# A change to a kernel

A Trainium2 kernel in raw Bass. Each change is traced through the code before it is run; then its result is given, and at the end why.

## The inputs

From the reference program:

~~~python
kernel_name = 'mk_xattn_seq_d2_seqx_r4_306c3e'
~~~

The reference program's inputs, by name, type and shape:

~~~text
x: float32 [128, 128, 256]
ctx_1024: float32 [128, 128, 256]
L0_xattn_ln1_g: float32 [256]
L0_xattn_ln1_b: float32 [256]
L0_xattn_sa_wq: float32 [256, 256]
L0_xattn_sa_bq: float32 [256]
L0_xattn_sa_wk: float32 [256, 256]
L0_xattn_sa_bk: float32 [256]
L0_xattn_sa_wv: float32 [256, 256]
L0_xattn_sa_bv: float32 [256]
L0_xattn_sa_wo: float32 [256, 256]
L0_xattn_sa_bo: float32 [256]
L0_xattn_ln2_g: float32 [256]
L0_xattn_ln2_b: float32 [256]
L0_xattn_ca_wq: float32 [256, 256]
L0_xattn_ca_bq: float32 [256]
L0_xattn_ca_wk: float32 [256, 256]
L0_xattn_ca_bk: float32 [256]
L0_xattn_ca_wv: float32 [256, 256]
L0_xattn_ca_bv: float32 [256]
L0_xattn_ca_wo: float32 [256, 256]
L0_xattn_ca_bo: float32 [256]
L0_xattn_ln3_g: float32 [256]
L0_xattn_ln3_b: float32 [256]
L0_xattn_fc1_w: float32 [256, 1024]
L0_xattn_fc1_b: float32 [1024]
L0_xattn_fc2_w: float32 [1024, 256]
L0_xattn_fc2_b: float32 [256]
L1_xattn_trans_W: float32 [512, 256]
L1_xattn_trans_b: float32 [256]
~~~

## The kernel

This version passes the check below. Parts that the changes do not touch are left out, as marked.

~~~python
from contextlib import ExitStack
import numpy as np
import concourse.bass as bass
from concourse import mybir
F32 = mybir.dt.float32
F32R = mybir.dt.float32r
BF16 = mybir.dt.bfloat16
ALU = mybir.AluOpType
ACT = mybir.ActivationFunctionType
AX_X = mybir.AxisListType.X
P = 128
TILES = 128
E = 256
KC = E // P
H = 16
HD = E // H
FF = 1024
FC = FF // P
G = 4
# ... lines 20 to 26 stand in the diff
    ctx = ExitStack()
    with ctx:
        def sb(name, shape, dt=F32):
            return ctx.enter_context(nc.sbuf_tensor(name, shape, dt))
# ... lines 31 to 46 left out
        w_hi = {k: sb(f"w_{k}_hi", [P, *v], F32R) for k, v in wshapes.items()}
        w_lo = {k: sb(f"w_{k}_lo", [P, *v], F32R) for k, v in wshapes.items()}
# ... lines 49 to 53 left out
        bias_ckv = sb("bias_ckv", [P, 2 * E])
        bias_cq = sb("bias_cq", [P, E])
# ... lines 56 to 61 left out
        c_in = [rows_in[:, U + i, :] for i in range(U)]
        xt_hi = sb("xt_hi", [P, KC, P], F32R)
        xt_lo = sb("xt_lo", [P, KC, P], F32R)
        ct_hi = [sb(f"ct_hi{i}", [P, KC, P], F32R) for i in range(U)]
        ct_lo = [sb(f"ct_lo{i}", [P, KC, P], F32R) for i in range(U)]
        cw = [sb(f"cw{i}", [P, E]) for i in range(U)]
# ... lines 68 to 71 left out
        kct_hi = sb("kct_hi", [P, G, P], F32R)
        kct_lo = sb("kct_lo", [P, G, P], F32R)
        skt_hi = sb("skt_hi", [P, G, P], F32R)
# ... lines 75 to 83 stand in the diff
        kcd = sb("kcd", [P, H, 2, HD])
        x2t_hi = sb("x2t_hi", [P, KC, P], F32R)
        x2t_lo = sb("x2t_lo", [P, KC, P], F32R)
        h3t_hi = sb("h3t_hi", [P, KC, M * P], F32R)
        h3t_lo = sb("h3t_lo", [P, KC, M * P], F32R)
# ... lines 89 to 91 left out
        x3 = sb("x3", [P, E])
# ... lines 93 to 102 left out
        qs = {c: sb(f"qs_{c}", [P, H, 2, HD], F32R) for c in "sc"}
        qt = dict.fromkeys("sc", sb("qt", [P, G, G, P], F32R))
        nm = {c: sb(f"nm_{c}", [P, G, 32], F32R) for c in "sc"}
        mdiag = dict.fromkeys("sc", sb("mdiag", [P, G, P], F32R))
# ... lines 107 to 113 stand in the diff
        at_lo = dict.fromkeys("sc", sb("at_lo", [P, KC, P], F32R))
        mask_f, mask_tf = osb["s"][:, 0, :], osb["s"][:, 1, :]
        xres = {"s": [sb(f"xres_s{i}", [P, E]) for i in range(2)], "c": [sb("xres_c", [P, E])] * 2}
        x1 = sb("x1", [P, E])
        x2 = sb("x2", [P, E])
        xhat = [sb("xhat0", [P, E])] + [sb("xhat1", [P, E])] * 2
        bst = [sb(f"bst{n}", [P, 6]) for n in range(3)]
        bmv = [sb(f"bmv{n}", [P, 2]) for n in range(3)]
# ... lines 122 to 128 stand in the diff
        st_scaled, st_split, st_cst, st_bmm, st_setup = sem("st_scaled"), sem("st_split"), sem("st_cst"), sem("st_bmm"), sem("st_setup")
        st_ones = sem("st_ones")
        st_hi, st_badd = sem("st_hi"), sem("st_badd")
# ... lines 132 to 138 stand in the diff
                 "fatt", "trfa", "fatt_t", "fy", "fpre", "ftan", "fout", "x2b")
        s = {n: sem("s_" + n) for n in names}
        per_chain = ("qs_hi", "qs_lo", "trq", "qt", "sc", "nm", "trm", "mdiag", "sct", "exp", "pv", "osb", "tro",
                     "rinv", "att", "tra", "at_hi", "at_lo", "y", "x", "xres")
        sc_ = {c: {n: sem(f"s_{c}_{n}") for n in per_chain} for c in "sc"}
        ln_s = [{n: sem(f"s_ln{k}_{n}") for n in ("st", "mv", "var", "rstd", "xhat")} for k in range(3)]
        BIAS_BANKS = [A0, A1, B0, C0, sc[:, 0, :]]
        F1_BANKS = [C0, B0, A0, A1]
        def tile_of(dram, index):
            if isinstance(index, int):
# ... lines 149 to 155 stand in the diff
        def lds(at):
            return 16 * (at[0] + at[1] // U + 1)
        wjobs = [("sqk", "L0_xattn_sa_wq", 0, 0.25, 0, E), ("sqk", "L0_xattn_sa_wk", 0, 1.0, E, E),
                 ("sv", "L0_xattn_sa_wv", 0, 1.0, 0, E), ("so", "L0_xattn_sa_wo", None, 1.0, 0, E),
# ... lines 160 to 171 left out
        def live(at):
            return not isinstance(at[0], int) or 0 <= U * at[0] + at[1] < TILES
        def steps(eng, slot):
            for u in range(U):
                slot(0, u)
            with eng.Fori(1, TILES // U - 1) as i:
                for u in range(U):
                    slot(i, u)
# ... lines 180 to 190 stand in the diff
            def row(dst, name):
                sp.dma_start(dst, d[name].partition_broadcast(P)).then_inc(ld_cst, 16)
            for dst, src in ((ident[:, :], d["c_ident"]), (rope_c[:, :], d["c_rope_c"]), (rope_s[:, :], d["c_rope_s"]),
                             (mask_f, d["c_mask"]), (mask_tf, d["c_mask_t"]), (dmask[:, :], d["c_dmask"])):
                sp.dma_start(dst, src).then_inc(ld_cst, 16)
# ... lines 196 to 208 left out
            for j in range(len(wjobs)):
                if j >= 2:
                    sp.wait_ge(st_split, j - 1)
                    if j - 2 in LN_JOBS:
                        sp.wait_ge(st_bmm, LN_JOBS.index(j - 2) + 1)
# ... lines 214 to 218 left out
                sp.dma_start(wview(j)[0], src_ap.rearrange("(k p) n -> p k n", p=P)).then_inc(ld_w[j % 2], 16)
            def load(at):
                if not live(at):
                    return
                r = at[1] % U
                src = at[0] * U + at[1]
# ... lines 225 to 240 stand in the diff
                sp.wait_ge(q, 16 * TILES // 2)
        @block.tensor
        def _(pe):
            pe.wait_ge(st_cst, 1)
            for m, j in enumerate(LN_JOBS):
                pe.wait_ge(ld_w[j % 2], 16 * (j // 2 + 1))
                raw, ln = wview(j)[0], wjobs[j][2]
                if wjobs[j][0] == "f1":
                    for c in range(FC):
                        for k in range(KC):
                            mm = pe.matmul(BIAS_BANKS[m][:, c:c + 1], raw[:, k, c * P:(c + 1) * P], ln_b[:, ln, k:k + 1],
                                           start=(k == 0), stop=(k == KC - 1))
                else:
                    for k in range(KC):
                        mm = pe.matmul(BIAS_BANKS[m][:, 0:E], ln_brep[:, ln, k, :], raw[:, k, :],
                                       start=(k == 0), stop=(k == KC - 1))
                mm.then_inc(st_bmm, 1)
            pe.wait_ge(st_setup, 1)
            def transposes(out, src, count):
                for k in range(count):
                    t = pe.transpose(out[:, k * P:(k + 1) * P], src[:, k * P:(k + 1) * P], ident[:, :])
                return t
            def split3(out, a_hi, a_lo, b_hi, b_lo, k, first, last):
# ... lines 264 to 304 stand in the diff
                mm.then_inc(s["kvc"], 1)
            def trq(c, at):
                pe.wait_ge(sc_[c]["qs_hi"], n(at))
# ... lines 308 to 324 stand in the diff
            def causal_mask(mask):
                for b in range(G):
                    pe.matmul(sc[:, b, :].rearrange("p (g k) -> p g k", g=G), ident_bf[:, :],
                              mask[:, :].unsqueeze(1).broadcast_to([P, G, P]), start=True, stop=False,
                              skip_group_check=True)
            def scores(c, at):
                kh = keys_of(c, at)[0]
# ... lines 332 to 340 stand in the diff
                    for b in range(G):
                        mm = pe.matmul(sc[:, g, b * P:(b + 1) * P], qt[c][:, g, b, :], kh[:, g, :],
                                       start=(b == 0 and c == "c"), stop=(b == G - 1), skip_group_check=True)
                    mm.then_inc(sc_[c]["sc"], 1)
            def trm(c, at):
                pe.wait_ge(sc_[c]["nm"], n(at))
# ... lines 347 to 362 stand in the diff
                              stop=False, skip_group_check=True)
                for g in range(G):
                    for kk in (kh, kl):
                        mm = pe.matmul(sc[:, g, :], kk[:, g, :], qt[c][:, g, :, :].rearrange("p b q -> p (b q)"),
                                       start=False, stop=(kk is kl), skip_group_check=True)
# ... lines 368 to 377 stand in the diff
                    for b in range(G):
                        mm = pe.matmul(bank_of[c]["pv"][32 * b:32 * b + 32, g * P:(g + 1) * P],
                                       vaug[c][at[1] % 2][:, G * g + b, :], pt[c][:, g, b, :], start=True, stop=True,
                                       skip_group_check=True)
# ... lines 382 to 387 stand in the diff
                transposes(bank_of[c]["a"], att[c][:, :, :].rearrange("p h e -> p (h e)"), KC)\
                    .then_inc(sc_[c]["tra"], 1)
            def y(c, at):
# ... lines 391 to 393 left out
                for k in range(KC):
                    mm = split3(bank_of[c]["y"][:, 0:E], at_hi[c][:, k, :], at_lo[c][:, k, :], w_hi[w][:, k, :],
                                w_lo[w][:, k, :], k, k == 0, k == KC - 1)
                mm.then_inc(sc_[c]["y"], 1)
            def trx2(at):
                pe.wait_ge(ln_s[1]["xhat"], n(at))
                transposes(B0, xhat[1][:, :], KC).then_inc(s["trx2"], 1)
            def qc(at):
                pe.wait_ge(s["x2t_hi"], n(at))
                pe.wait_ge(s["x2t_lo"], n(at))
                for k in range(KC):
                    mm = split3(B0[:, 0:E], x2t_hi[:, k, :], x2t_lo[:, k, :], w_hi["cq"][:, k, :],
                                w_lo["cq"][:, k, :], k, k == 0, k == KC - 1)
                mm.then_inc(s["qc"], 1)
            def trx3(at):
# ... lines 409 to 424 stand in the diff
                                    w_lo["f1"][:, kk, c * P:(c + 1) * P], h3t_hi[:, kk, :], h3t_lo[:, kk, :],
                                    kk, kk == 0, kk == KC - 1)
                    if c % 2:
                        mm.then_inc(s["f1"], 1)
            def f2(at):
                j = at[1] % M
                gd = 2 * at[0] + at[1] // M + 1
                pe.wait_ge(s["hid_hi"], FP * gd)
                pe.wait_ge(s["hid_lo"], FP * gd)
                need(pe, s["fpre"], n(at, 0))
                for c in range(FC):
                    mm = split3(C0[:, 0:E], hid_hi[:, c, j * P:(j + 1) * P], hid_lo[:, c, j * P:(j + 1) * P],
                                w_hi["f2"][:, c, :], w_lo["f2"][:, c, :], c, c == 0, c == FC - 1)
                mm.then_inc(s["f2"], 1)
            def trf(at):
                pe.wait_ge(s["x3"], n(at))
                transposes(C0, x3[:, :], KC).then_inc(s["trf"], 1)
            def fs(at):
# ... lines 443 to 445 left out
                for k in range(KC):
                    mm = split3(C0[:, 0:P], x3t_hi[:, k, :], x3t_lo[:, k, :], ch[:, k, :], cl[:, k, :],
                                k, k == 0, k == KC - 1)
                mm.then_inc(s["fs"], 1)
# ... lines 450 to 452 left out
            def fy(at):
                pe.wait_ge(s["fatt_t"], n(at))
                pe.wait_ge(s["cw"], n(at))
                pe.matmul(C0[:, 0:E], fatt_t[:, :], cw[at[1] % U][:, :], start=True, stop=False, skip_group_check=True)
                for k in range(KC):
                    mm = split3(C0[:, 0:E], x3t_hi[:, k, :], x3t_lo[:, k, :], w_hi["t1"][:, k, :],
# ... lines 459 to 496 stand in the diff
        def _(dve):
            def sub(out, a, hi, signal):
                dve.tensor_tensor(out, a, hi.bitcast(F32), ALU.subtract).then_inc(signal, 1)
# ... lines 500 to 537 left out
            def layernorm(k, src, at):
# ... lines 539 to 544 left out
                dve.tensor_scalar(xhat[k][:, :], src, bmv[k][:, 0:1], rstd[k][:, 0:1], ALU.subtract, ALU.mult)\
                    .then_inc(q["xhat"], 1)
            def ln1(at):
                if not live(at):
                    return
# ... lines 550 to 561 stand in the diff
                v = src.rearrange("p (h s e) -> p h s e", s=2, e=HD // 2)
                o = out2.rearrange("p (h s e) -> p h s e", s=2, e=HD // 2)
                nh = width // HD
                for half in range(2):
                    w = dve.tensor_tensor(o[:, :, half, :], v[:, :, 1 - half, :],
# ... lines 567 to 574 stand in the diff
                need(dve, rsin_used, count)
                rotate(rsin[:, 0:width], t[:, :], sig_b, width)
                dve.wait_ge(sig_b, n(at))
                dve.wait_ge(sig_a, n(at))
# ... lines 579 to 585 stand in the diff
                need(dve, sc_["c"]["pv"], n(at, -1))
                dve.wait_ge(s["kvc"], n(at))
                dve.tensor_tensor(vaug["c"][at[1] % 2][:, :, 0:HD], A1[:, E:2 * E].rearrange("p (h e) -> p h e", e=HD),
                                  bias_ckv[:, E:2 * E].rearrange("p (h e) -> p h e", e=HD), ALU.add)\
                    .then_inc(s["v_c"], 1)
            def qs_lo(c, at):
                dve.wait_ge(sc_[c]["qs_hi"], n(at))
                src = (qkf[:, 0:E] if c == "s" else qcf[:, :]).rearrange("p (h e) -> p h e", e=HD)
                sub(qs[c][:, :, 1, :], src, qs[c][:, :, 0, :], sc_[c]["qs_lo"])
            def skt_lo_(at):
                dve.wait_ge(s["skt_hi"], n(at))
                sub(skt_lo[:, :, :], A1[:, :].rearrange("p (k q) -> p k q", q=P), skt_hi[:, :, :], s["skt_lo"])
            def kct_lo_(at):
                dve.wait_ge(s["kct_hi"], n(at))
                sub(kct_lo[:, :, :], A0[:, :].rearrange("p (k q) -> p k q", q=P), kct_hi[:, :, :], s["kct_lo"])
            def maxima(c, at):
                for half in (slice(0, 2), slice(2, 4)):
                    dve.wait_ge(sc_[c]["sc"], G * n(at, 0) + half.stop)
                    w = dve.tensor_reduce(nm[c][:, half, 0:G], sc[:, half, :].rearrange("p g (b k) -> p g b k", b=G),
                                          AX_X, ALU.max, negate=True)
                w.then_inc(sc_[c]["nm"], 1)
            def mdiag_(c, at):
                dve.wait_ge(sc_[c]["trm"], n(at))
                dve.tensor_tensor(mdiag[c][:, :, :], bank_of[c]["m"][:, 0:P].unsqueeze(1).broadcast_to([P, G, P]),
                                  dmask[:, :].unsqueeze(2).broadcast_to([P, G, P]), ALU.mult)\
                    .then_inc(sc_[c]["mdiag"], 1)
# ... lines 612 to 619 left out
            def at_lo_(c, at):
                dve.wait_ge(sc_[c]["at_hi"], n(at))
                sub(at_lo[c][:, :, :], bank_of[c]["a"][:, 0:E].rearrange("p (k q) -> p k q", k=KC), at_hi[c][:, :, :],
                    sc_[c]["at_lo"])
# ... lines 624 to 633 left out
            def x2t_lo_(at):
                dve.wait_ge(s["x2t_hi"], n(at))
                sub(x2t_lo[:, :, :], B0[:, 0:E].rearrange("p (k q) -> p k q", k=KC), x2t_hi[:, :, :], s["x2t_lo"])
            def h3t_lo_(at):
                j = at[1] % M
                dve.wait_ge(s["h3t_hi"], n(at))
                sub(h3t_lo[:, :, j * P:(j + 1) * P], B0[:, 0:E].rearrange("p (k q) -> p k q", k=KC),
                    h3t_hi[:, :, j * P:(j + 1) * P], s["h3t_lo"])
            def hid_lo_(i, u):
# ... lines 643 to 645 left out
                for c in range(FP):
                    dve.wait_ge(s["hid_hi"], FP * (gd - 1) + c + 1)
                    sub(hid_lo[:, 2 * c:2 * c + 2, :], hid[c % 2][:, :, :], hid_hi[:, 2 * c:2 * c + 2, :], s["hid_lo"])
            def x3_(at):
                dve.wait_ge(s["f2"], n(at))
                dve.wait_ge(s["x2b"], n(at))
                need(dve, s["fout"], n(at, 0))
                dve.tensor_tensor(x3[:, :], C0[:, 0:E], x2b[at[1] % U][:, :], ALU.add).then_inc(s["x3"], 1)
            def x3t_lo_(at):
                dve.wait_ge(s["x3t_hi"], n(at))
                sub(x3t_lo[:, :, :], C0[:, 0:E].rearrange("p (k q) -> p k q", k=KC), x3t_hi[:, :, :], s["x3t_lo"])
            def fmax_(at):
                dve.wait_ge(s["fs"], n(at))
                dve.tensor_reduce(fmax[:, :], C0[:, 0:P], AX_X, ALU.max, negate=True).then_inc(s["fmax"], 1)
            def fatt_(at):
                dve.wait_ge(s["fexp"], n(at))
                dve.reciprocal(frec[:, :], fsum[:, :]).then_inc(s["frec"], 1)
                dve.wait_ge(s["frec"], n(at))
                dve.tensor_scalar(fatt[:, :], fexp[:, :], frec[:, 0:1], None, ALU.mult).then_inc(s["fatt"], 1)
            def fpre_(at):
                dve.wait_ge(s["fy"], n(at))
# ... lines 667 to 705 stand in the diff
        @block.scalar
        def _(act):
# ... lines 708 to 720 stand in the diff
                src = (qkf[:, 0:E] if c == "s" else qcf[:, :]).rearrange("p (h e) -> p h e", e=HD)
                copy(qs[c][:, :, 0, :], src, sc_[c]["qs_hi"])
            def twice(dst, src, at, ready, used, signal):
                act.wait_ge(ready, n(at))
                need(act, used, n(at, 0))
                v = src.rearrange("p (h e) -> p h e", e=HD).unsqueeze(2).broadcast_to([P, H, 2, HD])
                copy(dst[:, :, :, :], v, signal)
# ... lines 728 to 736 stand in the diff
                w.then_inc(sc_[c]["qt"], 1)
            def skt_hi_(at):
                act.wait_ge(s["trk"], n(at))
                need(act, sc_["s"]["sct"], G * n(at, 0))
                copy(skt_hi[:, :, :], A1[:, :].rearrange("p (k q) -> p k q", q=P), s["skt_hi"])
            def kct_hi_(at):
                act.wait_ge(s["trkc"], n(at))
# ... lines 744 to 757 stand in the diff
                       .then_inc(sc_[c]["exp"], 1)
            def osb_(c, at):
                act.wait_ge(sc_[c]["pv"], n(at))
                copy(osb[c][:, :, :].rearrange("p g q -> p (g q)"), bank_of[c]["pv"][:, :], sc_[c]["osb"])
            def at_hi_(c, at):
                act.wait_ge(sc_[c]["tra"], n(at))
                copy(at_hi[c][:, :, :], bank_of[c]["a"][:, 0:E].rearrange("p (k q) -> p k q", k=KC), sc_[c]["at_hi"])
            def x2t_hi_(at):
                act.wait_ge(s["trx2"], n(at))
                copy(x2t_hi[:, :, :], B0[:, 0:E].rearrange("p (k q) -> p k q", k=KC), s["x2t_hi"])
            def h3t_hi_(at):
                j = at[1] % M
                act.wait_ge(s["trx3"], n(at))
                if j == 0:
                    need(act, s["f1"], FP * (2 * at[0] + at[1] // M))
                copy(h3t_hi[:, :, j * P:(j + 1) * P], B0[:, 0:E].rearrange("p (k q) -> p k q", k=KC), s["h3t_hi"])
            def gelus(i, u):
                gd = group(i, u)
                if gd is None:
                    return
                for c in range(FC):
# ... lines 779 to 781 left out
                    act.activation(hid[c // 2 % 2][:, c % 2, :], F1_BANKS[c // 2][:, c % 2 * M * P:(c % 2 + 1) * M * P],
                                   ACT.Gelu_apprx_tanh, bias=bias_f1[:, c:c + 1]).then_inc(s["gelu"], 1)
            def x3t_hi_(at):
                act.wait_ge(s["trf"], n(at))
                copy(x3t_hi[:, :, :], C0[:, 0:E].rearrange("p (k q) -> p k q", k=KC), s["x3t_hi"])
            def fexp_(at):
                act.wait_ge(s["fmax"], n(at))
                act.activation(fexp[:, :], C0[:, 0:P], ACT.Exp, bias=fmax[:, 0:1], accum_out=fsum[:, :])\
                   .then_inc(s["fexp"], 1)
            def fatt_t_(at):
                act.wait_ge(s["trfa"], n(at))
                copy(fatt_t[:, :], C0[:, 0:P], s["fatt_t"])
            def ftan_(at):
# ... lines 795 to 824 stand in the diff
        def _(pool):
            pool.wait_ge(st_setup, 1)
            def cosines(at, out, t, width, ready, signal, used, used2):
                pool.wait_ge(ready, n(at))
# ... lines 829 to 832 left out
                pool.tensor_tensor(out[:, :].rearrange("p (h e) -> p h e", e=HD),
                                   t[:, :].rearrange("p (h e) -> p h e", e=HD),
                                   rope_c[:, :].unsqueeze(1).broadcast_to([P, nh, HD]), ALU.mult).then_inc(signal, 1)
            def rstd_(k, at):
# ... lines 837 to 843 left out
            def xres_s(at):
                if not live(at):
                    return
                pool.wait_ge(ld_x[at[1] % U], lds(at))
# ... lines 848 to 850 left out
            def xres_c(at):
                pool.wait_ge(sc_["s"]["x"], n(at))
                need(pool, sc_["c"]["x"], n(at, 0))
                pool.tensor_tensor(xres["c"][at[1] % 2][:, :], x1[:, :], bias_co[:, :], ALU.add)\
# ... lines 855 to 861 stand in the diff
                if gd is None:
                    return
                need(pool, s["f2"], n((i, u - FUSE_LAG)))
                for c in range(FP):
                    pool.wait_ge(s["gelu"], FC * (gd - 1) + 2 * c + 2)
                    pool.tensor_tensor(hid_hi[:, 2 * c:2 * c + 2, :], hid[c % 2][:, :, :],
                                       ones_f[:, :].unsqueeze(1).broadcast_to([P, 2, M * P]), ALU.mult).then_inc(s["hid_hi"], 1)
            def fout_(at):
                pool.wait_ge(s["ftan"], n(at))
# ... lines 871 to 891 stand in the diff
    inv = (f(1.0) / f(10000.0) ** (np.arange(0, HD, 2, dtype=f) / f(HD))).astype(f)
# ... lines 893 to 914 left out
~~~

## The check

Each version is built for the chip and then run in the instruction-level simulator with its race detector on. The run must end, and the outputs must be finite and agree with the reference within bounds. A version can fail by a data race, a semaphore race, a deadlock, NaN or inf, wrong values, a read of memory that it has not written, or a refusal by the build. The simulator fills memory that was never written with NaN and refuses most reads of bytes that still belong to an earlier tile. The race detector takes semaphore waits and drains, with what follows from them, as order. Queue order serves between TensorE's matmuls and transposes, except in the row-tile case below; on another engine it does not order a compute instruction's write after an earlier compute instruction's read, whatever the distance. It also counts as data races, when nothing orders them, two engines on one PSUM bank and 32-partition quadrant, reads included; two matmuls from different row tiles of one tiling mode into one bank and quadrant; and two Pool instructions in which different Q7 cores both read or both write the same 16 partitions, the cores being counted from each operand's start partition. A wait on an engine's compute instruction covers its earlier compute instructions. Most reads of SBUF or PSUM bytes last written under another tensor's name are refused, padding included.

## Change 1, to the kernel above

~~~diff
--- before.py
+++ after.py
@@ -20,7 +20,7 @@
 M = 2
 FP = FC // 2
 U = 4
-FUSE_LAG = 3
+FUSE_LAG = 4
 EPS = 1e-5
 NEG = -3.0e38
 def build(nc, d, out_d):
@@ -75,9 +75,8 @@
         skt_lo = sb("skt_lo", [P, G, P], F32R)
         tqk = sb("tqk", [P, 2 * E])
         qkf = sb("qkf", [P, 2 * E])
-        tkc = sb("tkc", [P, E])
+        tkc = tqc = sb("tkc", [P, E])
         kcf = sb("kcf", [P, E])
-        tqc = sb("tqc", [P, E])
         qcf = sb("qcf", [P, E])
         rsin = sb("rsin", [P, 2 * E])
         kd = sb("kd", [P, H, 2, HD])
@@ -107,7 +106,7 @@
         pt = dict.fromkeys("sc", sb("pt", [P, G, G, P]))
         stage = [pt["s"][:, :, :, :].rearrange("p b g q -> p (b g q)"), rows_in[:, :, :].rearrange("p r n -> p (r n)")]
         ln_brep = x2b_all[:, 0:3 * KC * P].rearrange("p (l k n) -> p l k n", l=3, k=KC)
-        osb = dict.fromkeys("sc", sb("osb", [P, G, P]))
+        osb = {c: sb(f"osb_{c}", [P, G, P]) for c in "sc"}
         rinv = {c: sb(f"rinv_{c}", [P, H]) for c in "sc"}
         att = dict.fromkeys("sc", sb("att", [P, H, HD]))
         at_hi = dict.fromkeys("sc", sb("at_hi", [P, KC, P], F32R))
@@ -122,7 +121,7 @@
         rstd = [sb(f"rstd{n}", [P, 1]) for n in range(3)]
         sc = ctx.enter_context(nc.psum_tensor("sc", [P, G, 512], F32))
         A0, A1, B0, C0 = [ctx.enter_context(nc.psum_tensor(n, [P, 512], F32)) for n in ("A0", "A1", "B0", "C0")]
-        bank_of = {"s": {"q": A0, "m": A1, "pv": B0, "o": B0, "a": B0, "y": B0},
+        bank_of = {"s": {"q": A0, "m": A1, "pv": A1, "o": B0, "a": B0, "y": B0},
                    "c": {"q": B0, "m": B0, "pv": B0, "o": B0, "a": B0, "y": B0}}
         ld_w = [sem(f"ld_w{i}") for i in range(2)]
         ld_cst = sem("ld_cst")
@@ -132,7 +131,7 @@
         ld_x = [sem(f"ld_x{i}") for i in range(G)]
         ld_c = [sem(f"ld_c{i}") for i in range(G)]
         st_o = [sem(f"st_o{i}") for i in range(2)]
-        names = ("trx", "xt_hi", "xt_lo", "xc_hi", "xc_lo", "qk", "kvc", "vcw", "tqk", "r1", "r2", "qkf", "tkc", "r1k", "r2k", "kcf",
+        names = ("trx", "trc", "vs", "xt_hi", "xt_lo", "xc_hi", "xc_lo", "qk", "kvc", "vcw", "tqk", "r1", "r2", "qkf", "tkc", "r1k", "r2k", "kcf",
                  "v_s", "v_c", "cw", "kd", "kcd", "trk", "skt_hi", "skt_lo", "trkc", "kct_hi", "kct_lo",
                  "trx2", "x2t_hi", "x2t_lo", "qc", "tqc", "r1q", "r2q", "qcf", "trx3", "h3t_hi", "h3t_lo",
                  "f1", "gelu", "hid_hi", "hid_lo", "f2", "x3", "trf", "x3t_hi", "x3t_lo", "fs", "fmax", "fexp", "frec",
@@ -149,7 +148,8 @@
                 return dram[index]
             return dram[bass.ds(index, 1), :, :].rearrange("a p n -> p (a n)")
         def n(at, k=1):
-            return U * at[0] + at[1] + k
+            count = U * at[0] + at[1] + k
+            return min(count, TILES) if isinstance(count, int) else count
         def need(eng, sm, count):
             if not isinstance(count, int) or count > 0:
                 eng.wait_ge(sm, count)
@@ -180,11 +180,11 @@
             for u in range(U + FUSE_LAG):
                 slot(TILES // U - 1 + u // U, u % U)
         def tiles(i, u):
-            return (i, u), (i, u - 1), (i, u - FUSE_LAG)
+            return (i, u), (i, u - 1), (i, u - 2), (i, u - FUSE_LAG)
         def group(i, u):
-            return 2 * i + u // M if u % M == 0 and live((i, u - 1)) else None
+            return 2 * i + u // M if u % M == 1 and live((i, u - 2)) else None
         def before(i, u):
-            return 2 * i + (u - 1) // M
+            return 2 * i + u // M - 1
         block = ctx.enter_context(nc.Block())
         @block.sync
         def _(sp):
@@ -225,16 +225,16 @@
                 need(sp, ln_s[0]["xhat"], n(at, -3))
                 need(sp, sc_["s"]["xres"], n(at, -3))
                 sp.dma_start(x_in[r], tile_of(d["x"], src)).then_inc(ld_x[r], 16)
-                need(sp, s["trx"], n(at, -3))
+                need(sp, s["trc"], n(at, -3))
                 sp.dma_start(c_in[r], tile_of(d["ctx_1024"], src)).then_inc(ld_c[r], 16)
             def slot(i, u):
-                load((i, u + 3))
-                f = tiles(i, u)[2]
+                load((i, u + 2))
+                f = tiles(i, u)[3]
                 if live(f):
                     sp.wait_ge(s["fout"], n(f))
                     sp.dma_start(tile_of(out_d, f[0] * U + f[1]), o_out[f[1] % 2][:, :]).then_inc(st_o[f[1] % 2], 16)
             sp.wait_ge(st_setup, 1)
-            for u in range(3):
+            for u in range(2):
                 load((0, u))
             steps(sp, slot)
             for q in st_o:
@@ -264,41 +264,48 @@
                 pe.matmul(out, a_hi, b_hi, start=first, stop=False, skip_group_check=True)
                 pe.matmul(out, a_hi, b_lo, start=False, stop=False, skip_group_check=True)
                 return pe.matmul(out, a_lo, b_hi, start=False, stop=last, skip_group_check=True)
-            def trx(at):
-                u = at[1]
-                pe.wait_ge(ln_s[0]["xhat"], n(at))
-                pe.wait_ge(ld_c[u % U], lds(at))
+            def trc(at):
+                v = at[1] + 1
+                pe.wait_ge(ld_c[at[1] % U], lds(at))
                 need(pe, s["kct_hi"], n(at, 0))
                 need(pe, s["kct_lo"], n(at, 0))
-                if u % M == 1:
-                    need(pe, s["gelu"], FC * before(*at))
-                transposes(A0[:, 0:E], xhat[0][:, :], KC)
-                transposes(A0[:, E:2 * E], c_in[u % U], KC).then_inc(s["trx"], 1)
+                if v % M == 0:
+                    need(pe, s["gelu"], FC * before(at[0], v))
+                transposes(A0[:, E:2 * E], c_in[at[1] % U], KC).then_inc(s["trc"], 1)
+            def trx(at):
+                pe.wait_ge(ln_s[0]["xhat"], n(at))
+                transposes(A0[:, 0:E], xhat[0][:, :], KC).then_inc(s["trx"], 1)
             def qk(at):
                 u = at[1]
                 pe.wait_ge(s["xt_hi"], n(at))
                 pe.wait_ge(s["xt_lo"], n(at))
                 need(pe, sc_["s"]["mdiag"], n(at, 0))
-                if u % M == 1:
-                    need(pe, s["gelu"], FC * before(*at))
+                need(pe, s["skt_hi"], n(at, 0))
+                need(pe, s["skt_lo"], n(at, 0))
                 for k in range(KC):
                     mm = split3(A1[:, :], xt_hi[:, k, :], xt_lo[:, k, :], w_hi["sqk"][:, k, :],
                                 w_lo["sqk"][:, k, :], k, k == 0, k == KC - 1)
                 mm.then_inc(s["qk"], 1)
-            def vcw(at):
+            def vs(at):
+                need(pe, s["xc_hi"], n(at, 0))
+                need(pe, s["xc_lo"], n(at, 0))
+                pe.wait_ge(s["xt_hi"], n(at))
+                pe.wait_ge(s["xt_lo"], n(at))
+                for k in range(KC):
+                    mm = split3(A0[:, 0:E], xt_hi[:, k, :], xt_lo[:, k, :], w_hi["sv"][:, k, :], w_lo["sv"][:, k, :],
+                                k, k == 0, False)
+                mm.then_inc(s["vs"], 1)
+            def vcw(at, alone):
                 ch, cl = ct_hi[at[1] % U], ct_lo[at[1] % U]
                 pe.wait_ge(s["xc_hi"], n(at))
                 pe.wait_ge(s["xc_lo"], n(at))
                 for k in range(KC):
-                    split3(A0[:, 0:E], xt_hi[:, k, :], xt_lo[:, k, :], w_hi["sv"][:, k, :], w_lo["sv"][:, k, :],
-                           k, k == 0, False)
-                for k in range(KC):
                     mm = split3(A0[:, E:2 * E], ch[:, k, :], cl[:, k, :], w_hi["t2"][:, k, :],
-                                w_lo["t2"][:, k, :], k, False, k == KC - 1)
+                                w_lo["t2"][:, k, :], k, alone and k == 0, k == KC - 1)
                 mm.then_inc(s["vcw"], 1)
             def kvc(at):
                 ch, cl = ct_hi[at[1] % U], ct_lo[at[1] % U]
-                pe.wait_ge(s["tqk"], n(at))
+                pe.wait_ge(sc_["s"]["osb"], n(at))
                 for k in range(KC):
                     mm = split3(A1[:, :], ch[:, k, :], cl[:, k, :], w_hi["ckv"][:, k, :],
                                 w_lo["ckv"][:, k, :], k, k == 0, k == KC - 1)
@@ -308,17 +315,19 @@
                 pe.wait_ge(sc_[c]["qs_lo"], n(at))
                 if c == "s":
                     pe.wait_ge(s["v_s"], n(at))
-                    pe.wait_ge(s["cw"], n(at))
+                    need(pe, s["cw"], n(at, 0))
                 flat = qs[c][:, :, :, :].rearrange("p h s e -> p (h s e)").bitcast(F32)
                 transposes(bank_of[c]["q"], flat, G).then_inc(sc_[c]["trq"], 1)
             def trk(at):
                 pe.wait_ge(s["kd"], n(at))
-                pe.wait_ge(s["tkc"], n(at))
-                pe.wait_ge(s["v_c"], n(at))
+                pe.wait_ge(s["tqk"], n(at))
+                need(pe, s["tkc"], n(at, 0))
+                need(pe, s["v_c"], n(at, 0))
                 transposes(A1, kd[:, :, :, :].rearrange("p h s e -> p (h s e)"), G).then_inc(s["trk"], 1)
             def trkc(at):
                 pe.wait_ge(s["kcd"], n(at))
-                pe.wait_ge(sc_["s"]["qt"], n(at))
+                pe.wait_ge(sc_["s"]["qt"], n(at, 2))
+                pe.wait_ge(s["cw"], n(at))
                 transposes(A0, kcd[:, :, :, :].rearrange("p h s e -> p (h s e)"), G).then_inc(s["trkc"], 1)
             def keys_of(c, at):
                 return (skt_hi, skt_lo) if c == "s" else (kct_hi, kct_lo)
@@ -332,9 +341,9 @@
                 pe.wait_ge(sc_[c]["qt"], n(at))
                 pe.wait_ge(s["skt_hi" if c == "s" else "kct_hi"], n(at))
                 if c == "s":
-                    need(pe, sc_["c"]["exp"], G * n(at, 0))
+                    need(pe, sc_["c"]["exp"], G * n(at, -1))
                 else:
-                    pe.wait_ge(sc_["s"]["exp"], G * n(at))
+                    pe.wait_ge(sc_["s"]["exp"], G * n(at, 2))
                 if c == "s":
                     causal_mask(mask_bf)
                 for g in range(G):
@@ -347,16 +356,18 @@
                 if c == "s":
                     pe.wait_ge(s["skt_hi"], n(at))
                     pe.wait_ge(s["skt_lo"], n(at))
+                    if (at[1] + 1) % M == 0:
+                        need(pe, s["gelu"], FC * before(at[0], at[1] + 1))
                 else:
                     pe.wait_ge(sc_["c"]["qt"], n(at))
                 pe.transpose(bank_of[c]["m"][:, 0:P], nm[c][:, :, :].rearrange("p b g -> p (b g)").bitcast(F32),
                              ident[:, :]).then_inc(sc_[c]["trm"], 1)
             def scores_t(c, at):
                 kh, kl = keys_of(c, at)
-                pe.wait_ge(sc_[c]["mdiag"], n(at))
                 pe.wait_ge(s["skt_lo" if c == "s" else "kct_lo"], n(at))
                 if c == "s":
                     causal_mask(mask_t_bf)
+                pe.wait_ge(sc_[c]["mdiag"], n(at))
                 for g in range(G):
                     pe.matmul(sc[:, g, :], ones_r[32 * g:32 * g + 32, :],
                               mdiag[c][32 * g:32 * g + 32, :, :].rearrange("p b q -> p (b q)"), start=(c == "c"),
@@ -368,10 +379,7 @@
                     mm.then_inc(sc_[c]["sct"], 1)
             def pv(c, at):
                 if c == "s":
-                    need(pe, s["h3t_hi"], n(at, 0))
-                    need(pe, s["h3t_lo"], n(at, 0))
-                    if at[1] % M == 0:
-                        need(pe, s["gelu"], FC * (2 * at[0] + at[1] // M))
+                    pe.wait_ge(s["tqk"], n(at, 2))
                 pe.wait_ge(s["v_s" if c == "s" else "v_c"], n(at))
                 for g in range(G):
                     pe.wait_ge(sc_[c]["exp"], G * n(at, 0) + g + 1)
@@ -382,6 +390,11 @@
                 mm.then_inc(sc_[c]["pv"], 1)
             def tro(c, at):
                 pe.wait_ge(sc_[c]["osb"], n(at))
+                if c == "s":
+                    need(pe, s["h3t_hi"], n(at, 0))
+                    need(pe, s["h3t_lo"], n(at, 0))
+                    if at[1] % M == 0:
+                        need(pe, s["gelu"], FC * before(at[0], at[1] + 2))
                 transposes(bank_of[c]["o"], osb[c][:, :, :].rearrange("p g q -> p (g q)"), G).then_inc(sc_[c]["tro"], 1)
             def tra(c, at):
                 pe.wait_ge(sc_[c]["att"], n(at))
@@ -409,16 +422,16 @@
                 pe.wait_ge(ln_s[2]["xhat"], n(at))
                 transposes(B0, xhat[2][:, :], KC).then_inc(s["trx3"], 1)
             def f1(i, u):
-                gd, k, f = group(i, u), (i, u - 1), (i, u - FUSE_LAG)
+                gd, (a, k, m, f) = group(i, u), tiles(i, u)
                 if gd is None:
                     return
-                pe.wait_ge(s["h3t_hi"], n(k))
-                pe.wait_ge(s["h3t_lo"], n(k))
+                pe.wait_ge(s["h3t_hi"], n(m))
+                pe.wait_ge(s["h3t_lo"], n(m))
                 need(pe, s["fpre"], n(f))
-                if live((i, u)):
-                    pe.wait_ge(s["kct_hi"], n((i, u)))
-                    pe.wait_ge(s["kct_lo"], n((i, u)))
-                    pe.wait_ge(sc_["s"]["mdiag"], n((i, u)))
+                for q in ("kct_hi", "kct_lo", "tkc", "v_c"):
+                    pe.wait_ge(s[q], n(k))
+                for q in ("skt_hi", "skt_lo"):
+                    pe.wait_ge(s[q], n(a))
                 for c in range(FC):
                     for kk in range(KC):
                         mm = split3(F1_BANKS[c // 2][:, c % 2 * M * P:(c % 2 + 1) * M * P], w_hi["f1"][:, kk, c * P:(c + 1) * P],
@@ -459,38 +472,40 @@
                                 w_lo["t1"][:, k, :], k, False, k == KC - 1)
                 mm.then_inc(s["fy"], 1)
             def slot(i, u):
-                a, k, f = tiles(i, u)
-                A, K, F = live(a), live(k), live(f)
+                a, k, m, f = tiles(i, u)
+                A, K, X, F = live(a), live(k), live(m), live(f)
+                if K: scores("s", k)
+                if X: tro("s", m)
+                if K: trc(k)
                 if A: trx(a)
+                if X: tra("s", m)
+                if K: trm("s", k)
+                if K: scores_t("s", k)
+                if X: y("s", m)
+                if A: qk(a)
+                if X: trx2(m)
+                if F: f2(f)
+                if X: qc(m)
                 if K: pv("s", k)
-                if A: qk(a)
-                if K: tro("s", k)
-                if A: vcw(a)
-                if K: tra("s", k)
-                if A: kvc(a)
-                if K: y("s", k)
-                if F: f2(f)
-                if K: trx2(k)
                 if F: trf(f)
-                if K: qc(k)
+                if A: vs(a)
+                if K: vcw(k, not A)
+                if X: trq("c", m)
+                if K: kvc(k)
+                if F: fs(f)
                 if A: trk(a)
-                if F: fs(f)
-                if K: trq("c", k)
-                if K: scores("c", k)
+                if X: scores("c", m)
                 if F: trfa(f)
+                if A: trq("s", a)
+                if X: trm("c", m)
                 if F: fy(f)
-                if A: trq("s", a)
-                if K: trm("c", k)
-                if K: scores_t("c", k)
-                if A: trkc(a)
-                if K: pv("c", k)
-                if A: scores("s", a)
-                if K: tro("c", k)
-                if K: tra("c", k)
-                if A: trm("s", a)
-                if K: y("c", k)
-                if A: scores_t("s", a)
-                if K: trx3(k)
+                if X: scores_t("c", m)
+                if X: pv("c", m)
+                if K: trkc(k)
+                if X: tro("c", m)
+                if X: tra("c", m)
+                if X: y("c", m)
+                if X: trx3(m)
                 f1(i, u)
             steps(pe, slot)
         @block.vector
@@ -550,12 +565,16 @@
                 dve.wait_ge(ld_x[at[1] % U], lds(at))
                 need(dve, s["trx"], n(at, 0))
                 layernorm(0, x_in[at[1] % U], at)
-            def xc_lo(at):
+            def xt_lo_(at):
+                dve.wait_ge(s["xt_hi"], n(at))
+                need(dve, s["xc_hi"], n(at, 0))
+                need(dve, s["vs"], n(at, 0))
+                sub(xt_lo[:, :, :], A0[:, 0:E].rearrange("p (k q) -> p k q", q=P), xt_hi[:, :, :], s["xt_lo"])
+            def ct_lo_(at):
                 u = at[1]
                 dve.wait_ge(s["xc_hi"], n(at))
+                dve.wait_ge(s["xt_hi"], n(at, 2))
                 need(dve, s["fs"], n(at, -3))
-                need(dve, s["vcw"], n(at, 0))
-                sub(xt_lo[:, :, :], A0[:, 0:E].rearrange("p (k q) -> p k q", q=P), xt_hi[:, :, :], s["xt_lo"])
                 sub(ct_lo[u % U][:, :, :], A0[:, E:2 * E].rearrange("p (k q) -> p k q", q=P), ct_hi[u % U][:, :, :],
                     s["xc_lo"])
             def rotate(out2, src, sig, width):
@@ -567,8 +586,10 @@
                                           rope_s[:, half * 8:half * 8 + 8].unsqueeze(1).broadcast_to([P, nh, 8]),
                                           ALU.mult)
                 w.then_inc(sig, 1)
-            def bias_add(at, out, bank, bias, ready, signal):
+            def bias_add(at, out, bank, bias, ready, signal, used=(), count=0):
                 dve.wait_ge(ready, n(at))
+                for q in used:
+                    need(dve, q, count)
                 dve.tensor_tensor(out, bank, bias, ALU.add).then_inc(signal, 1)
             def rope(at, t, out, width, sig_t, sig_a, sig_b, sig_o, rsin_used, count):
                 dve.wait_ge(sig_t, n(at))
@@ -579,7 +600,8 @@
                 dve.tensor_tensor(out[:, :], out[:, :], rsin[:, 0:width], ALU.add).then_inc(sig_o, 1)
             def v_s(at):
                 need(dve, sc_["s"]["pv"], n(at, 0))
-                dve.wait_ge(s["vcw"], n(at))
+                dve.wait_ge(s["vs"], n(at))
+                need(dve, s["vcw"], n(at, 0))
                 dve.tensor_tensor(vaug["s"][at[1] % 2][:, :, 0:HD], A0[:, 0:E].rearrange("p (h e) -> p h e", e=HD),
                                   bias_sv[:, :].rearrange("p (h e) -> p h e", e=HD), ALU.add).then_inc(s["v_s"], 1)
             def v_c(at):
@@ -667,39 +689,40 @@
                 need(dve, s["fout"], n(at, 0))
                 dve.tensor_tensor(fpre[:, :], C0[:, 0:E], bias_t[:, :], ALU.add).then_inc(s["fpre"], 1)
             def slot(i, u):
-                a, k, f = tiles(i, u)
-                A, K, F = live(a), live(k), live(f)
-                if A: xc_lo(a)
+                a, k, m, f = tiles(i, u)
+                A, K, X, F = live(a), live(k), live(m), live(f)
+                if K: maxima("s", k)
+                if X: normalise("s", m)
+                if A: xt_lo_(a)
+                if K: ct_lo_(k)
+                if K: mdiag_("s", k)
+                if X: at_lo_("s", m)
+                if X: residual("s", m)
                 if A: bias_add(a, tqk[:, :], A1[:, :], bias_sqk[:, :], s["qk"], s["tqk"])
-                if K: normalise("s", k)
-                if A: rope(a, tqk, qkf, 2 * E, s["tqk"], s["r1"], s["r2"], s["qkf"], s["qcf"], n(a, -1))
+                if X: x2t_lo_(m)
+                if A: rope(a, tqk, qkf, 2 * E, s["tqk"], s["r1"], s["r2"], s["qkf"], s["kcf"], n(a, -1))
+                if F: x3_(f)
+                if X: bias_add(m, tqc[:, :], B0[:, 0:E], bias_cq[:, :], s["qc"], s["tqc"], (s["r1k"], s["r2k"]), n(m))
+                if X: rope(m, tqc, qcf, E, s["tqc"], s["r1q"], s["r2q"], s["qcf"], s["qkf"], n(m, 3))
+                if X: qs_lo("c", m)
                 if A: v_s(a)
-                if K: at_lo_("s", k)
                 if A: qs_lo("s", a)
-                if A: bias_add(a, tkc[:, :], A1[:, 0:E], bias_ckv[:, 0:E], s["kvc"], s["tkc"])
-                if K: residual("s", k)
-                if A: v_c(a)
-                if A: rope(a, tkc, kcf, E, s["tkc"], s["r1k"], s["r2k"], s["kcf"], s["qkf"], n(a))
-                if F: x3_(f)
-                if K: x2t_lo_(k)
-                if K: bias_add(k, tqc[:, :], B0[:, 0:E], bias_cq[:, :], s["qc"], s["tqc"])
-                if K: rope(k, tqc, qcf, E, s["tqc"], s["r1q"], s["r2q"], s["qcf"], s["kcf"], n(a) if A else n(k))
-                if K: qs_lo("c", k)
+                if F: x3t_lo_(f)
+                if K: bias_add(k, tkc[:, :], A1[:, 0:E], bias_ckv[:, 0:E], s["kvc"], s["tkc"], (s["r1q"], s["r2q"]), n(k, 0))
+                if K: v_c(k)
+                if K: rope(k, tkc, kcf, E, s["tkc"], s["r1k"], s["r2k"], s["kcf"], s["qcf"], n(k, 0))
+                if F: fmax_(f)
+                if F: fatt_(f)
+                if X: maxima("c", m)
                 if A: skt_lo_(a)
-                if F: x3t_lo_(f)
-                if F: fmax_(f)
-                if K: maxima("c", k)
-                if F: fatt_(f)
-                if K: mdiag_("c", k)
+                if X: mdiag_("c", m)
                 if F: fpre_(f)
-                if A: kct_lo_(a)
-                if A: maxima("s", a)
-                if K: normalise("c", k)
-                if K: at_lo_("c", k)
-                if A: mdiag_("s", a)
-                if K: residual("c", k)
                 ln1((i, u + 1))
-                if K: h3t_lo_(k)
+                if X: normalise("c", m)
+                if X: at_lo_("c", m)
+                if K: kct_lo_(k)
+                if X: residual("c", m)
+                if X: h3t_lo_(m)
                 hid_lo_(i, u)
             ln1((0, 0))
             steps(dve, slot)
@@ -708,13 +731,16 @@
             act.wait_ge(st_setup, 1)
             def copy(out, src, signal):
                 act.copy(out, src).then_inc(signal, 1)
-            def xc_hi(at):
-                u = at[1]
+            def xt_hi_(at):
+                act.wait_ge(s["trx"], n(at))
+                need(act, s["trc"], n(at, 0))
+                need(act, s["vs"], n(at, 0))
+                copy(xt_hi[:, :, :], A0[:, 0:E].rearrange("p (k q) -> p k q", q=P), s["xt_hi"])
+            def ct_hi_(at):
+                act.wait_ge(s["trc"], n(at))
+                act.wait_ge(s["trx"], n(at, 2))
                 need(act, s["fs"], n(at, -3))
-                act.wait_ge(s["trx"], n(at))
-                need(act, s["vcw"], n(at, 0))
-                copy(xt_hi[:, :, :], A0[:, 0:E].rearrange("p (k q) -> p k q", q=P), s["xt_hi"])
-                copy(ct_hi[u % U][:, :, :], A0[:, E:2 * E].rearrange("p (k q) -> p k q", q=P), s["xc_hi"])
+                copy(ct_hi[at[1] % U][:, :, :], A0[:, E:2 * E].rearrange("p (k q) -> p k q", q=P), s["xc_hi"])
             def qs_hi(c, at):
                 act.wait_ge(s["qkf" if c == "s" else "qcf"], n(at))
                 need(act, sc_[c]["trq"], n(at, 0))
@@ -728,9 +754,9 @@
             def qt_(c, at):
                 act.wait_ge(sc_[c]["trq"], n(at))
                 if c == "s":
-                    need(act, sc_["c"]["sct"], G * n(at, 0))
+                    need(act, sc_["c"]["sct"], G * n(at, -1))
                 else:
-                    act.wait_ge(sc_["s"]["sct"], G * n(at))
+                    act.wait_ge(sc_["s"]["sct"], G * n(at, 2))
                 for b in range(G):
                     part = slice(32 * b, 32 * b + 32)
                     w = act.copy(qt[c][part, :, b, :], bank_of[c]["q"][part, :].rearrange("p (g q) -> p g q", q=P))
@@ -744,14 +770,15 @@
                 need(act, sc_["c"]["sct"], G * n(at, 0))
                 copy(kct_hi[:, :, :], A0[:, :].rearrange("p (k q) -> p k q", q=P), s["kct_hi"])
             def cw_(at):
-                act.wait_ge(s["v_s"], n(at))
+                act.wait_ge(s["vcw"], n(at))
+                act.wait_ge(s["v_s"], n(at, 2))
                 need(act, s["fy"], n(at, -3))
                 copy(cw[at[1] % U][:, :], A0[:, E:2 * E], s["cw"])
             def exps(c, at):
                 if c == "s":
-                    need(act, sc_["c"]["pv"], n(at, 0))
+                    need(act, sc_["c"]["pv"], n(at, -1))
                 else:
-                    need(act, sc_["s"]["pv"], n(at))
+                    act.wait_ge(sc_["s"]["pv"], n(at, 2))
                 for g in range(G):
                     act.wait_ge(sc_[c]["sct"], G * n(at, 0) + g + 1)
                     act.activation(pt[c][:, g, :, :].rearrange("p b q -> p (b q)"), sc[:, g, :], ACT.Exp)\
@@ -795,30 +822,31 @@
                 act.wait_ge(s["fpre"], n(at))
                 act.activation(fpre[:, :], fpre[:, :], ACT.Tanh).then_inc(s["ftan"], 1)
             def slot(i, u):
-                a, k, f = tiles(i, u)
-                A, K, F = live(a), live(k), live(f)
-                if A: xc_hi(a)
+                a, k, m, f = tiles(i, u)
+                A, K, X, F = live(a), live(k), live(m), live(f)
+                if A: xt_hi_(a)
+                if K: ct_hi_(k)
+                if X: at_hi_("s", m)
+                if K: exps("s", k)
+                if X: x2t_hi_(m)
+                if X: qs_hi("c", m)
                 if K: osb_("s", k)
+                if F: x3t_hi_(f)
                 if A: qs_hi("s", a)
                 if A: twice(kd, qkf[:, E:2 * E], a, s["qkf"], s["trk"], s["kd"])
-                if A: cw_(a)
-                if K: at_hi_("s", k)
-                if A: twice(kcd, kcf[:, :], a, s["kcf"], s["trkc"], s["kcd"])
-                if K: x2t_hi_(k)
-                if F: x3t_hi_(f)
+                if X: qt_("c", m)
+                if K: cw_(k)
+                if F: fexp_(f)
                 if A: skt_hi_(a)
-                if K: qs_hi("c", k)
-                if K: qt_("c", k)
-                if F: fexp_(f)
+                if K: twice(kcd, kcf[:, :], k, s["kcf"], s["trkc"], s["kcd"])
                 if F: fatt_t_(f)
-                if K: exps("c", k)
+                if X: exps("c", m)
+                if X: osb_("c", m)
                 if A: qt_("s", a)
-                if A: kct_hi_(a)
-                if K: osb_("c", k)
-                if K: at_hi_("c", k)
+                if K: kct_hi_(k)
+                if X: at_hi_("c", m)
                 if F: ftan_(f)
-                if A: exps("s", a)
-                if K: h3t_hi_(k)
+                if X: h3t_hi_(m)
                 gelus(i, u)
             steps(act, slot)
         @block.gpsimd
@@ -855,7 +883,7 @@
                     .then_inc(sc_["c"]["xres"], 1)
             def x2b_(at):
                 pool.wait_ge(sc_["c"]["x"], n(at))
-                need(pool, s["x3"], n(at, -3))
+                need(pool, s["x3"], n(at, -1))
                 pool.tensor_tensor(x2b[at[1] % U][:, :], x2[:, :], bias_f2[:, :], ALU.add).then_inc(s["x2b"], 1)
             def hid_hi_(i, u):
                 gd = group(i, u)
@@ -871,21 +899,20 @@
                 need(pool, st_o[at[1] % 2], 16 * (2 * at[0] + at[1] // 2))
                 pool.tensor_tensor(o_out[at[1] % 2][:, :], fpre[:, :], x3[:, :], ALU.add).then_inc(s["fout"], 1)
             def slot(i, u):
-                a, k, f = tiles(i, u)
-                A, K, F = live(a), live(k), live(f)
+                a, k, m, f = tiles(i, u)
+                A, K, X, F = live(a), live(k), live(m), live(f)
+                if X: rstd_(1, m)
+                if X: xres_c(m)
                 if A: cosines(a, qkf, tqk, 2 * E, s["tqk"], s["r1"], sc_["s"]["qs_lo"], s["kd"])
-                if K: rstd_(1, k)
-                if K: xres_c(k)
-                if A: cosines(a, kcf, tkc, E, s["tkc"], s["r1k"], s["kcd"], None)
-                if K: cosines(k, qcf, tqc, E, s["tqc"], s["r1q"], sc_["c"]["qs_lo"], None)
+                if X: cosines(m, qcf, tqc, E, s["tqc"], s["r1q"], sc_["c"]["qs_lo"], None)
+                if K: cosines(k, kcf, tkc, E, s["tkc"], s["r1k"], s["kcd"], None)
+                if K: xres_s(k)
                 if F: fout_(f)
-                if K: rstd_(2, k)
-                if K: x2b_(k)
                 rstd_(0, (i, u + 1))
-                xres_s((i, u + 1))
+                if X: rstd_(2, m)
+                if X: x2b_(m)
                 hid_hi_(i, u)
             rstd_(0, (0, 0))
-            xres_s((0, 0))
             steps(pool, slot)
 def shape_constants():
     f = np.float32
~~~

### Trace

1. Hunks in order.
- FUSE_LAG 3→4; tqc aliases tkc; osb splits into osb_s and osb_c (net +1 KiB per partition; the total cannot be formed from the printed lines).
- Self "pv" moves from B0 to A1; semaphores trc and vs are added; `n` clamps to TILES.
- `tiles` gives a, k, m, f = t, t-1, t-2, t-4 at slot t; `group` fires on odd u; `before` becomes 2i+u//M-1.
- SP loads two ahead and waits on trc.
- PE: trx splits into trc/trx, vcw into vs/vcw; kvc, trq, trk, trkc, scores, trm, scores_t, pv, tro and f1 get new waits; slot order is rewritten.
- DVE: xc_lo splits; bias_add gains `used`; v_s waits change; slot order is rewritten.
- ACT: xc_hi splits; the qt_, cw_ and exps waits shift; slot order is rewritten.
- Pool: x2b_'s wait changes; xres_s works on k; slot order is rewritten.

2. Do the group indices hold? At t=3, u=3: m=1, gd=1, tiles 0 and 1. At t=129: m=127, gd=64. `before` at even t gives t/2-1, the group issued at t-1: t=4 gives 1, t=128 gives 63. f2 at t=4 has f=(1,-4), so gd=2·1-2+1=1, matching. hid_hi at t=5 needs f2 of tile 1. These agree.

3. Loads: at slot t, tile t+2 replaces t-2 in four row buffers. `need(sp, s["trc"], n(at, -3))` asks for count t-1, which is tile t-2, finished in slot t-1. The xhat and xres counts match as well.

4. Bank A0. trc(k) needs kct of t-2; on slot 1 that is skipped, but `scores("s", k)` ahead of it waits for qt of tile 0, the last A0 reader. xt_hi waits for both trx(a) and trc(k); xt_lo needs xc_hi of k, so ACT finishes reading before DVE starts. vs then waits for all four copies. v_s needs vcw of k, and cw_ waits for v_s of n(k,2)=n(a), so DVE and ACT never share the bank. On slot 128 there is no vs, and `alone and k == 0` starts the group instead. Closed.

5. Bank A1. trm, mdiag, qk, tqk, pv, osb, kvc, tkc/v_c, trk, skt run in that order: qk needs mdiag, pv waits for `s["tqk"], n(at, 2)`, kvc for osb, trk for tkc and v_c, and f1 for skt, tkc and v_c. At t=129 the clamp holds these at 128. No collision appears.

6. Can the shared tkc be overwritten too early? The tqc write waits for r1k and r2k of m; the tkc write waits for r1q and r2q of n(k,0), which is m. rsin on slot 128 waits only for qkf, although kcf(126) read it last; kct_lo_(126) on slot 127 waits for kct_hi, which follows trkc, kcd and kcf, so the order exists through that chain. On slot 1 `qs_lo("s", a)` waits behind qkf before kcf's rotate. Ordered.

7. osb_s: the copy for k waits for pv(k), and tro(m) precedes pv(k) on PE, so the earlier read is covered. mask_f keeps the name osb_s.

8. Now the queues as a whole, at slot t=4 (i=1, u=0): a=4, k=3, m=2, f=0, all live. The early half on DVE: maxima s, normalise s, xt_lo, ct_lo, mdiag s, at_lo, residual. PE supplies scores, tro, trx, tra, trm, scores_t and y in a compatible order. The cross query, feed-forward and trk portions also advance: qs_hi c precedes osb s on ACT, and kvc waits for that osb.

9. The late half needs more care. DVE ends `if F: fpre_(f)`, `ln1((i, u + 1))`, `if X: normalise("c", m)`. ACT ends `if K: kct_hi_(k)`, `if X: at_hi_("c", m)`, `if F: ftan_(f)`. Pool has `if F: fout_(f)`, then `rstd_(0, (i, u + 1))`. Is there a cycle?

10. Follow ln1 of tile 5. Its `layernorm(0, ...)` ends in `tensor_scalar(xhat[k], src, bmv..., rstd[k][:, 0:1], ...)`. The only printed producer call for rstd 0 of that tile is Pool's `rstd_(0, (i, u + 1))`. Lines 539–544 and 837–843 are left out, so the literal wait is unseen, but DVE consumes what Pool's routine is named for, and a version without the wait could not be ordered.

11. Pool reaches rstd_ only past fout_(0), whose first line is `pool.wait_ge(s["ftan"], n(at))`, value 1. On slots 0–3 F is false, so nothing earlier exposes this. ftan(0) is on ACT behind `at_hi_("c", m)`, which begins `act.wait_ge(sc_[c]["tra"], n(at))`, value 3 for m=2.

12. tra c of tile 2 begins `pe.wait_ge(sc_[c]["att"], n(at))`, value 3. att c is made by DVE's `normalise("c", m)` (body in 612–619, inside the vector block), which stands after ln1 in DVE's queue. DVE cannot pass ln1 until rstd arrives.

13. The loop is thus DVE ln1(5) → Pool rstd_0(5) → Pool fout(0) → ACT ftan(0) → ACT at_hi c(2) → PE tra c(2) → DVE normalise c(2) → behind DVE ln1(5). Could any link have been met earlier? fpre(0) is issued before ln1, so ftan's own operand is ready, but a wait at the head of ACT's queue holds it; the Trainium skill's PSUM page calls the ScalarE, VectorE and GpSimdE queues strict FIFO. att count 3 needs tile 2, which is cross-attended only in this slot. In the old order normalise c, at_lo and residual c came before ln1, which broke the loop.

14. Remaining places, briefly. x2b's `n(at, -1)` asks for x3 of t-4, already implied by fout_. The clamp serves the tail slots 128 and 129. kct_hi_(k) waits for c sct of m, reached before normalise c. None alters the finding.

15. Weighing: the printed waits order the data accesses examined, and the riskier shared buffers close. The four-engine cycle at slot 4 holds on every schedule, because queue order is fixed. The forecast is that the run stalls at the first slot where a fused tile is live, with DVE, Pool, ACT and PE all waiting.

Verdict before the run: it deadlocks (chance of passing: 4 in 100).

### Result

The version deadlocked.

~~~text
DeadlockException: Deadlock detected!
simulate(): machine quiescent with 16 timeline(s) still parked — deadlock:
  Core 0: ACT waits for PE, PE waits for DVE, DVE waits for PL, PL waits for ACT.
  The program has branches, so an instruction said to be still to come may never run.
  Core 0: ACT is stuck at I-6303 (TensorCopy, kernel.py:733): s_c_tra (
~~~

## Trying a fix

Step 13 found this cycle. The message gives ACT, PE, DVE, PL in that ring; ACT stands at I-6303 (kernel.py:733) on s_c_tra, its count cut off. The repair must free `ln1`; moving Pool's `rstd_(0, (i, u + 1))` before `fout_(f)` needs only the likely variance wait.

~~~diff
--- before.py
+++ after.py
@@ -908,6 +908,6 @@
                 if K: cosines(k, kcf, tkc, E, s["tkc"], s["r1k"], s["kcd"], None)
                 if K: xres_s(k)
+                rstd_(0, (i, u + 1))
                 if F: fout_(f)
-                rstd_(0, (i, u + 1))
                 if X: rstd_(2, m)
                 if X: x2b_(m)
~~~

DVE reaches `ln1` after `fpre_(f)`, which needs only the previous tile's fout. Pool can then answer it without ftan, and DVE goes on to `normalise("c", m)`, freeing tra, at_hi, ftan and fout in turn. `rstd_(2, m)` stays behind fout, but its producer comes later still. No data wait or space changes. The risk is a race or value fault in the later slots, hidden so far, or a left-out wait. Chance of passing: 83 in 100.

The patched version passed the check.

The run confirms that the cycle is gone, and the check found no second fault behind it; the patched version was not run on a chip. The patch cures the fault and drops no wait; `fout_` gives up its place ahead of `rstd_`. ACT's `ftan_(f)` before `at_hi_("c", m)` is another place, untested. The variance wait was a guess at left-out lines. "Needs only the previous tile's fout" is false: `fpre_` also has `dve.wait_ge(s["fy"], n(at))`.

## Why change 1 failed

The rule is that an in-order queue holds a ready instruction behind a blocked one, so a circle of such heads never moves. The Trainium skill's PSUM page calls the ScalarE, VectorE and GpSimdE queues strict FIFO.

In the earlier kernel Pool also ran `fout_(f)` first, but DVE placed `normalise("c", k)` before ln1. The waits cannot be met on a chip either, so it would hang; not run.

The trace in hindsight. The forecast was right, by the right cause. Steps 11 to 13 decided it, and their values hold when recounted at slot 4, where a, k, m, f are 4, 3, 2, 0.

One detail of step 1 is wrong: `scores_t` gets no new wait, as its `mdiag` wait only moves below `causal_mask`, while `qk`, which does gain waits on `skt_hi` and `skt_lo`, is missing from that list. `trq` and `scores` are listed too, but only the counts of waits that they already had change.

Steps 10 and 12 rested on left-out lines: the wait inside layernorm, rstd_'s body and normalise's signal. The message's "DVE waits for PL" and "PE waits for DVE" bear these edges out. The patched version's pass leaves no checker fault in the data-order doubts of steps 3 to 7.

To carry over. When a software pipeline's per-engine slot orders are rewritten, follow each in-order queue's blocked head across engines in the first slot where every stage is live, and in the filling and draining slots too; a next-tile statistic queued behind a last-stage wait can close a cycle.
